# A change to a kernel

A Trainium2 kernel in raw Bass. Each change is traced through the code before it is run; then its result is given, and at the end why.

## The inputs

From the reference program:

~~~python
kernel_name = 'mk_audio_tower_d1_tok_audfeat512_r4_428c8b'
~~~

The reference program's inputs, by name, type and shape:

~~~text
x: float32 [16, 512, 128]
L0_tok_W0: float32 [128, 1024]
L0_tok_b0: float32 [128]
L0_tok_pos0: float32 [1, 127, 128]
L0_tok_W1: float32 [128, 2048]
L0_tok_b1: float32 [128]
L0_tok_pos1: float32 [1, 63, 128]
L0_tok_W2: float32 [128, 4096]
L0_tok_b2: float32 [128]
L0_tok_pos2: float32 [1, 31, 128]
L0_tok_scale_emb: float32 [3, 128]
L0_attn_w_qkv: float32 [384, 128]
L0_attn_w_agg: float32 [128, 128]
L0_attn_b_agg: float32 [128]
L0_ffn_expert_weights: float32 [1024, 2]
L0_ffn_expert_indices: int32 [1024, 2]
L0_ffn_w1: float32 [8, 128, 512]
L0_ffn_w2: float32 [8, 512, 128]
~~~

## The kernel

This version passes the check below. Parts that the changes do not touch are left out, as marked.

~~~python
from contextlib import ExitStack
import concourse.bass as bass
from concourse import mybir
F32 = mybir.dt.float32
F32R = mybir.dt.float32r
I32 = mybir.dt.int32
U32 = mybir.dt.uint32
ALU = mybir.AluOpType
ACT = mybir.ActivationFunctionType
AX_X = mybir.AxisListType.X
P = 128
BATCH, CTX = 16, 512
# ... lines 13 to 43 left out
ROUND_TILES = (3, 3, 3, 3, 3, 3, 3, 2)
ROUNDS = len(ROUND_TILES)
ROUND = max(ROUND_TILES)
TILES_BEFORE = [sum(ROUND_TILES[:n]) for n in range(ROUNDS + 1)]
# ... lines 48 to 60 left out
LATE_Z = 9
# ... lines 62 to 109 left out
def build(nc, x0, x1, wt, pos, bias, wqkv, wagg, bagg, consts, ew, ei, w1, w2, z0, out):
    with ExitStack() as ctx:
# ... lines 112 to 165 left out
        zs = sb("zs", [P, ROUND, ROW])
# ... lines 167 to 199 left out
        w1_sb = sb("w1_sb", [P, EXPERTS, FFN])
        w2_sb = sb("w2_sb", [P, EXPERTS, FC, P])
        w1_now = sb("w1_now", [P, ROUND, FFN])
        w2_now = sb("w2_now", [P, ROUND, FC, P])
        hidT = sb("hidT", [P, ROUND, FC, P])
        zsT = sb("zsT", [P, ROUND, P])
        y_sb = sb("y_sb", [P, 2, ROUND, P])
# ... lines 207 to 226 left out
        w1_in, w2_in = sem("w1_in"), sem("w2_in")
# ... lines 228 to 233 left out
        tok_done, hT_ready = sem("tok_done"), sem("hT_ready")
        h_turned, h_ready = sem("h_turned"), sem("h_ready")
        stats_ready, mv_ready = sem("stats_ready"), sem("mv_ready")
        eps_added, rstd_ready, hb_ready = sem("eps_added"), sem("rstd_ready"), sem("hb_ready")
# ... lines 238 to 258 left out
        w1_ready, w2_ready, hid_done, hidT_ready = sem("w1_ready"), sem("w2_ready"), sem("hid_done"), sem("hidT_ready")
# ... lines 260 to 265 left out
        def _(sp):
# ... lines 267 to 321 left out
            for c in range(BATCH + 1):
# ... lines 323 to 329 left out
                if 0 <= n < ROUNDS - 2:
# ... lines 331 to 341 left out
        def _(pool):
# ... lines 343 to 361 left out
            def keep_h(b):
                pool.wait_ge(z_ready, b * 2 + 2)
                if b > 3:
                    pool.wait_ge(h1_ready, b - 3)
                g.tensor_tensor(hb[:, b % 4], h_sb[:], bagg_sb[:].unsqueeze(1).to_broadcast([P, 2, P]),
                                ALU.add).then_inc(hb_ready, 1)
            def ffn_rstd(b):
                pool.wait_ge(mv2_ready, 2 * b + 2)
                g.tensor_tensor(var_eps2[:], mv2[:, :, 1], eps_t[:], ALU.add).then_inc(eps2_added, 1)
                pool.wait_ge(eps2_added, b + 1)
                g.tensor_tensor(rstd2[:], var_eps2[:], mhalf_t[:], ALU.pow).then_inc(rstd2_ready, 1)
            def two_rows(b):
                pool.wait_ge(z2_ready, 2 * b + 2)
                if b == 0:
                    pool.wait_ge(routed, 1)
                    pool.wait_ge(z_cleared, 16)
                    pool.wait_ge(pairs_ready, 1)
                z = z2[:, b % 2]
                g.tensor_copy(z[:, :, 1, 0:P], z[:, :, 0, 0:P]).then_inc(z2_twice, 1)
                ids = ids_t[:].rearrange("p (t b) k -> p t b k", t=2)
                g.tensor_copy(z[:, :, :, ID], ids[:, :, b, :]).then_inc(z2_twice, 1)
                weights = ew_sb[:].rearrange("p (t b) k -> p t b k", t=2)
                g.tensor_copy(z[:, :, :, WEIGHT], weights[:, :, b, :]).then_inc(z2_twice, 1)
                pool.wait_ge(z2_twice, 3 * b + 3)
            def scatter(b, t, k):
                n, col = ffn_rows(b, t), table(b, t) * TOP_K + k
                g.indirect_dma_start(
                    z_dram, bass.IndirectOffsetOnAxis(ap=slot_u[0:n, col:col + 1], axis=0),
                    z2[0:n, b % 2, t, k, :], None).then_inc(scattered[b % 2], 16)
            def first_scores(b, blk):
                pool.wait_ge(s1_done, 2 * b + blk + 1)
            def second_scores(b, blk):
                pool.wait_ge(s2_done, 2 * b + blk + 1)
            def scatter_y(n, i):
                if not (0 <= n < ROUNDS and i < ROUND_TILES[n]):
                    return
                if n == ROUNDS - 1:
                    pool.wait_ge(y_last, i + 1)
                else:
                    pool.wait_ge(y_ready, TILES_BEFORE[n] + i + 1)
                if i == 0:
                    pool.wait_ge(idx_ready, n + 1)
                if i:
                    pool.wait_ge(y_out[n % 2], 16 * (sum(ROUND_TILES[n % 2:n:2]) + i))
                elif n:
                    pool.wait_ge(y_out[(n - 1) % 2], 16 * sum(ROUND_TILES[(n - 1) % 2:n:2]))
                else:
                    pool.wait_ge(first_stored, 32 * FFN_B)
                at = TILES_BEFORE[n] + i
                g.indirect_dma_start(rows, bass.IndirectOffsetOnAxis(ap=idx_u[:, at:at + 1], axis=0),
                                     y_sb[:, n % 2, i, :], None, compute_op=ALU.add).then_inc(y_out[n % 2], 16)
            def fetch_w1(n, lo, hi):
                if not 0 <= n < ROUNDS:
                    return
                for i in range(lo, min(hi, ROUND_TILES[n])):
                    e = pool.value_load(te_i[0:1, TILES_BEFORE[n] + i:TILES_BEFORE[n] + i + 1],
                                        min_val=0, max_val=EXPERTS - 1)
                    if n:
                        pool.wait_ge(hid_done, TILES_BEFORE[n - 1] + i + 1)
                    g.tensor_copy(w1_now[:, i, :],
                                  w1_sb[:, bass.ds(e, 1), :].rearrange("p a f -> p (a f)")).then_inc(w1_ready, 1)
            def fetch_w2(n):
                if not 0 <= n < ROUNDS:
                    return
                for i in range(ROUND_TILES[n]):
                    e = pool.value_load(te_i[0:1, TILES_BEFORE[n] + i:TILES_BEFORE[n] + i + 1],
                                        min_val=0, max_val=EXPERTS - 1)
                    if n:
                        pool.wait_ge(y_done, n)
                    g.tensor_copy(w2_now[:, i].rearrange("p c d -> p (c d)"),
                                  w2_sb[:, bass.ds(e, 1), :, :].rearrange("p a c d -> p (a c d)")).then_inc(w2_ready, 1)
            for c in range(-2, BATCH):
                n, b = c - E0, c - 2
                if n == 0:
                    pool.wait_ge(w1_in, 16)
                    pool.wait_ge(tok_done, len(UNITS))
                    fetch_w1(0, 0, ROUND)
                paced = c < BATCH - 1
                if 0 <= b - 1 < FFN_B - 1:
                    first_scores(c, 0)
# ... lines 442 to 448 stand in the diff
                        first_scores(c, 1)
                    scatter(b, 0, 0)
                    if paced:
                        second_scores(c, 0)
                    scatter(b, 0, 1)
                    if b == FFN_B - 1:
                        scatter(b, 1, 0)
                if 0 < n <= ROUNDS and paced:
# ... lines 457 to 463 stand in the diff
                if c + 2 < BATCH:
                    stage1(c + 2)
# ... lines 466 to 478 stand in the diff
                if 0 <= c - 1 < FFN_B:
                    ffn_rstd(c - 1)
        @block.scalar
        def _(act):
            s = nc.scalar
            def h_copy(b):
                act.wait_ge(h_turned, b + 1)
                if b:
                    act.wait_ge(hb_ready, b)
                    act.wait_ge(z_ready, 2 * b)
                s.copy(h_sb[:], m_ps[:, 1, 0:2 * P].rearrange("p (t d) -> p t d", t=2)).then_inc(h_ready, 1)
            def zT_copy(b):
                act.wait_ge(z_turned, b + 1)
                s.copy(zT[:], m_ps[:, 2, 0:N]).then_inc(zT_ready, 1)
            def q_high(b):
                if b in DOUBLED:
                    act.wait_ge(q_d_ready, 2 * (b - DOUBLED[0]) + 2)
                else:
                    act.wait_ge(q_done, b + 1)
                s.copy(q_hi[:, b % 2, :, 0:N], q_src(b)).then_inc(q_hi_ready, 1)
            def k_high(b):
                act.wait_ge(k_done, b + 1)
                s.activation(k_a[:, b % 2, :, 0:N], m_ps[:, 1, 0:2 * N].rearrange("p (u n) -> p u n", u=2),
                             ACT.Copy, scale=c_sb[:, C_SGN:C_SGN + 1]).then_inc(k_hi_ready, 1)
            def exps(b, blk):
                n = TILE_N[blk]
                act.wait_ge(s2_done, 2 * b + blk + 1)
                for f in range(2):
                    s.activation(probs[0:n, blk, 2 * f:2 * f + 2].rearrange("p t u n -> p t (u n)"),
                                 s_ps[0:n, 2 * f:2 * f + 2, 0:2 * NE], ACT.Exp,
                                 scale=DH ** -0.5).then_inc(probs_ready, 1)
            def half_nmaxT_copy(b):
                act.wait_ge(max_placed, b + 1)
                s.copy(nmaxT[0:64], e_ps[0:64, 0:NE]).then_inc(max_half, 1)
            def o_raw_copy(b):
                act.wait_ge(pv_done, b + 1)
                if b:
                    act.wait_ge(o_tok_ready, b)
                s.copy(o_raw[:].rearrange("p r j i -> p r (j i)")[:, :, 0:N],
                       m_ps[:, 0, 0:2 * N].rearrange("p (r n) -> p r n", r=2)).then_inc(o_raw_ready, 1)
            def late_v_copy(b):
                act.wait_ge(v_done, b + 1)
                s.copy(v_aug[:, b % 2, :, :, 0:DH],
                       m_ps[:, 0, 0:2 * P].rearrange("p (t h d) -> p t h d", t=2, h=HEADS)).then_inc(v_ready, 1)
            def weigh_y(n):
                if not 0 <= n < ROUNDS - 1:
                    return
                act.wait_ge(y_done, n + 1)
                if n >= 2:
                    act.wait_ge(y_out[n % 2], 16 * sum(ROUND_TILES[n % 2:n:2]))
                act.wait_ge(slot_w_ready, n + 1)
                for i in range(ROUND_TILES[n]):
                    at = TILES_BEFORE[n] + i
                    s.activation(y_sb[:, n % 2, i, :], e_ps[:, i * P:(i + 1) * P], ACT.Copy,
                                 scale=slot_w[:, at:at + 1]).then_inc(y_ready, 1)
            def last_y(i):
                n, at = ROUNDS - 1, TILES_BEFORE[ROUNDS - 1] + i
                act.wait_ge(y_last_done, i + 1)
                if i == 0:
                    act.wait_ge(y_out[n % 2], 16 * sum(ROUND_TILES[n % 2:n:2]))
                    act.wait_ge(slot_w_ready, n + 1)
                s.activation(y_sb[:, n % 2, i, :], e_ps[:, i * P:(i + 1) * P], ACT.Copy,
                             scale=slot_w[:, at:at + 1]).then_inc(y_last, 1)
            def last_exps(b):
                act.wait_ge(w1_ready, N_TILES)
                for i, (banks, f, blk) in enumerate(zip(SECOND, (0, 0, 1, 1), (0, 1, 0, 1))):
                    n = TILE_N[blk]
                    if i == 2:
                        o_raw_copy(b - 1)
                    act.wait_ge(s2_done, 2 * b + i + 1)
                    s.activation(last_probs[0:n, blk, 2 * f:2 * f + 2].rearrange("p t u n -> p t (u n)"),
                                 pair_of(banks)[0:n, :, 0:2 * NE], ACT.Exp, scale=DH ** -0.5).then_inc(probs_ready, 1)
            def gelu(n, i):
                if not (0 <= n < ROUNDS and i < ROUND_TILES[n]):
                    return
                act.wait_ge(hid_done, TILES_BEFORE[n] + i + 1)
                s.activation(hidT[:, i].rearrange("p c s -> p (c s)"), e_ps[:] if i % 2 else m_ps[:, 1, :],
                             ACT.Gelu).then_inc(hidT_ready, 1)
            def load_table(func):
                s.activation(warm[func][:], c_sb[:, C_SGN:C_SGN + 1], func)
# ... lines 559 to 591 left out
            for c in range(-2, BATCH):
                n = c - E0
                experts = 0 <= n < ROUNDS
# ... lines 595 to 599 left out
                if 0 <= c + 1 < LATE_Z:
# ... lines 601 to 608 left out
                if LATE_Z <= c + 1 < BATCH:
# ... lines 610 to 631 left out
                if n == ROUNDS - 1:
# ... lines 633 to 637 left out
                if n == ROUNDS - 1:
# ... lines 639 to 644 left out
        def _(dve):
# ... lines 646 to 737 left out
            def late_h_copy(b):
                dve.wait_ge(h_turned, b + 1)
                dve.wait_ge(hb_ready, b)
# ... lines 741 to 761 left out
                dve.wait_ge(k_hi_ready, b + 1)
                unit = c_sb[:, C_SEL:C_UP].rearrange("p (u n) -> p u n", u=2)[:, :, 0:1]
                v.scalar_tensor_tensor(out=k_b[:, b % 2, :, 0:N], in0=k_a[:, b % 2, :, 0:N].bitcast(F32),
                                       scalar=c_sb[:, C_UP:C_UP + 1], in1=unit.to_broadcast([P, 2, N]),
                                       op0=ALU.mult, op1=ALU.add).then_inc(k_b_ready, 1)
            def k_low(b):
                dve.wait_ge(k_hi_ready, b + 1)
                v.scalar_tensor_tensor(out=k_a[:, b % 2, :, 0:N],
                                       in0=m_ps[:, 1, 0:2 * N].rearrange("p (u n) -> p u n", u=2),
                                       scalar=c_sb[:, C_LOW:C_LOW + 1], in1=k_a[:, b % 2, :, 0:N].bitcast(F32),
                                       op0=ALU.mult, op1=ALU.add).then_inc(k_ready, 1)
            def v_copy(b):
                dve.wait_ge(v_done, b + 1)
                if b < 2:
                    dve.wait_ge(pads_set, 2)
                v.tensor_copy(v_aug[:, b % 2, :, :, 0:DH],
                              m_ps[:, 0, 0:2 * P].rearrange("p (t h d) -> p t h d", t=2, h=HEADS)).then_inc(v_ready, 1)
            def maxima(b, blk):
                n = TILE_N[blk]
                dve.wait_ge(s1_done, 2 * b + blk + 1)
                for f in range(2):
                    src = s_ps[0:n, 2 * f:2 * f + 2, 0:2 * NE].rearrange("p t (u n) -> p t u n", u=2)[:, :, :, 0:N]
                    v.tensor_reduce(nmax[0:n, blk, 2 * f:2 * f + 2, DH:DH + 2], src, AX_X, ALU.max,
                                    negate=True).then_inc(max_ready, 1)
            def last_maxima(b):
                for i, (banks, f, blk) in enumerate(zip(FIRSTS, (0, 0, 1, 1), (0, 1, 0, 1))):
                    n = TILE_N[blk]
                    dve.wait_ge(s1_done, 2 * b + i + 1)
                    src = pair_of(banks)[0:n, :, 0:2 * NE].rearrange("p t (u n) -> p t u n", u=2)[:, :, :, 0:N]
                    v.tensor_reduce(nmax[0:n, blk, 2 * f:2 * f + 2, DH:DH + 2], src, AX_X, ALU.max,
                                    negate=True).then_inc(max_ready, 1)
            def take_max(b):
                dve.wait_ge(max_placed, b + 1)
                v.scalar_tensor_tensor(out=q_lo[:, b % 2, :, 0:N], in0=q_lo[:, b % 2, :, 0:N].bitcast(F32),
                                       scalar=c_sb[:, C_UP:C_UP + 1],
                                       in1=m_ps[:, 2, 0:N].unsqueeze(1).to_broadcast([P, 2, N]),
                                       op0=ALU.mult, op1=ALU.add).then_inc(max_in, 1)
            def nmaxT_copy(b):
                dve.wait_ge(max_placed, b + 2)
                v.tensor_copy(nmaxT[64:P], e_ps[64:P, 0:NE]).then_inc(nmaxT_ready, 1)
            def turn(b):
                dve.wait_ge(o_raw_ready, b + 1)
                v.transpose(o_tok[:].rearrange("p r j i -> p (r j i)"),
                            o_raw[:].rearrange("p r j i -> p (r j i)")).then_inc(o_tok_ready, 1)
            def norm(b):
                dve.wait_ge(o_tok_ready, b + 1)
                v.reciprocal(rden[:], o_tok[:, :, :, DH]).then_inc(rden_ready, 1)
                dve.wait_ge(rden_ready, b + 1)
                v.tensor_tensor(o_sb[:].rearrange("p j r d -> p r j d"), o_tok[:, :, :, 0:DH],
                                rden[:].unsqueeze(3).to_broadcast([P, 2, NB, DH]), ALU.mult).then_inc(o_ready, 1)
                dve.wait_ge(o_ready, b + 1)
                if b:
                    dve.wait_ge(agg_done, b)
                v.transpose(o_T[:], o_sb[:].rearrange("p j r d -> p (j r d)")).then_inc(oT_ready, 1)
            def residual(b):
                dve.wait_ge(agg_done, b + 1)
                dve.wait_ge(hb_ready, b + 1)
                if b < FFN_B:
                    dst = h1k[:, b]
                else:
                    dst = h1[:, b % 2]
                    if b - 2 >= FFN_B:
                        dve.wait_ge(stored[b % 2], 32 * ((b - FFN_B) // 2))
                src = e_ps[:, 2 * P:4 * P] if b == BATCH - 2 else m_ps[:, 2, 0:2 * P]
                v.tensor_tensor(dst, src.rearrange("p (t d) -> p t d", t=2), hb[:, b % 4], ALU.add).then_inc(h1_ready, 1)
            def last_pads(b):
                dve.wait_ge(o_raw_ready, b)
                dve.wait_ge(probs_ready, 4 * b + 1)
                v.memset(m_ps[:, 0:2, N:32 * NB], 1.0).then_inc(pads_set, 1)
            def last_norm(b):
                for r in range(2):
                    dve.wait_ge(pv_done, b + 1 + r)
                    v.transpose(o_tok[:, r].rearrange("p j i -> p (j i)"), m_ps[:, r, 0:32 * NB]).then_inc(o_tok_ready, 1)
                    dve.wait_ge(o_tok_ready, b + 1 + r)
                    v.reciprocal(rden[:, r], o_tok[:, r, :, DH]).then_inc(rden_ready, 1)
                    dve.wait_ge(rden_ready, b + 1 + r)
                    v.tensor_tensor(o_sb[:, :, r, :], o_tok[:, r, :, 0:DH],
                                    rden[:, r].unsqueeze(2).to_broadcast([P, NB, DH]), ALU.mult).then_inc(o_ready, 1)
                dve.wait_ge(o_ready, b + 2)
                dve.wait_ge(agg_done, b)
# ... lines 842 to 847 stand in the diff
                    v.tensor_tensor(h1[0:n, b % 2, t, :], s_ps[0:n, t, 0:P], hb[0:n, b % 4, t, :],
                                    ALU.add).then_inc(h1_ready, 1)
            def ffn_stats(b):
                dve.wait_ge(h1_ready, b + 1)
                for t in range(2):
                    v.bn_stats(stats2[:, t, :], h1k[:, b, t, :]).then_inc(stats2_ready, 1)
                dve.wait_ge(stats2_ready, 2 * b + 2)
                for t in range(2):
                    v.bn_aggr(mv2[:, t, :], stats2[:, t, :]).then_inc(mv2_ready, 1)
            def ffn_z(b):
                dve.wait_ge(rstd2_ready, b + 1)
                if b >= 2:
                    dve.wait_ge(scattered[b % 2], 16 * TOP_K * 2 * (b // 2))
                for t in range(2):
                    v.tensor_scalar(z2[:, b % 2, t, 0, 0:P], h1k[:, b, t, :], mv2[:, t, 0:1], rstd2[:, t:t + 1],
                                    ALU.subtract, ALU.mult).then_inc(z2_ready, 1)
            def zsT_evac(n):
                if not 0 <= n < ROUNDS:
                    return
                m = ROUND_TILES[n]
                dve.wait_ge(zs_turned, n + 1)
                v.tensor_copy(zsT[:, 0:m, :].rearrange("p i s -> p (i s)"), e_ps[:, 0:m * P]).then_inc(zsT_ready, 1)
            def slots_of(n):
                if not 0 <= n < ROUNDS:
                    return
                m = ROUND_TILES[n]
                v.tensor_copy(slot_w[:, TILES_BEFORE[n]:TILES_BEFORE[n + 1]], zs[:, 0:m, WEIGHT]).then_inc(slot_w_ready, 1)
                v.tensor_scalar(idx_u[:, TILES_BEFORE[n]:TILES_BEFORE[n + 1]], zs[:, 0:m, ID], c_sb[:, C_FREE:C_FREE + 1], None,
                                ALU.min).then_inc(idx_ready, 1)
            lo_x(0)
            lo_x(1)
            lo_w(0)
            lo_w(1)
            lo_x(2)
            lo_x(3)
            lo_w(2)
            lo_w(3)
            lo_x(4)
            lo_x(5)
            lo_w(4)
            lo_w(5)
            lo_w(6)
            lo_w(7)
            prepare_comb()
            hT_evac(0)
            prepare_consts()
            route_onehot()
            hT_evac(1)
            route_ahead()
            route_tiles()
            hT_evac(2)
            for c in range(-2, BATCH + 1):
                n = c - E0
                if (c - 1, 1) in UNIT_ENDS:
                    hT_evac(UNIT_ENDS[(c - 1, 1)])
                if c == BATCH - 1:
                    last_maxima(c)
                elif 0 <= c < BATCH:
                    maxima(c, 0)
                if c == 0:
                    v_copy(0)
                    lo_x(7)
                if 0 <= c - 2 < FFN_B:
                    ffn_z(c - 2)
                if n == 0:
                    zsT_evac(0)
                    slots_of(0)
                if c + 1 >= LATE_Z and c + 1 < BATCH:
                    ln_z(c + 1)
                if 0 <= c < BATCH - 1:
                    maxima(c, 1)
                if c == BATCH:
                    last_norm(c - 1)
                    residual(c - 2)
                    last_residual(c - 1)
                    continue
                if c == BATCH - 1:
                    nmaxT_copy(c)
                elif c >= 0:
                    take_max(c)
# ... lines 928 to 959 left out
                if c + 2 < min(LATE_Z, BATCH):
# ... lines 961 to 977 left out
        def _(pe):
# ... lines 979 to 1027 left out
            def h_turn(b):
# ... lines 1029 to 1032 left out
                if 0 <= n < ROUNDS:
# ... lines 1034 to 1207 left out
            def zs_turn(n):
                if not 0 <= n < ROUNDS:
# ... lines 1210 to 1219 left out
            def hidden(n, i):
                if not (0 <= n < ROUNDS and i < ROUND_TILES[n]):
# ... lines 1222 to 1235 left out
            def down(n, lo, hi):
                if not 0 <= n < ROUNDS:
                    return
                for i in range(lo, min(hi, ROUND_TILES[n])):
                    pe.wait_ge(w2_ready, TILES_BEFORE[n] + i + 1)
                    if i == 0:
                        pe.wait_ge(hidT_ready, TILES_BEFORE[n + 1])
                        pe.wait_ge(zsT_ready, min(n + 2, ROUNDS))
                    elif n == ROUNDS - 1:
# ... lines 1245 to 1249 left out
                    if n == ROUNDS - 1:
# ... lines 1251 to 1272 left out
            def last_cycle(b):
                s1_pair(b, 0)
                s1_pair(b, 1)
                down(ROUNDS - 1, 1, ROUND)
# ... lines 1277 to 1296 left out
            for c in range(-2, BATCH):
# ... lines 1298 to 1305 left out
                if ahead1 and c + 1 < LATE_Z:
# ... lines 1307 to 1314 left out
                if ahead1 and c + 1 >= LATE_Z:
# ... lines 1316 to 1342 left out
                down(n, 0, 1 if n == ROUNDS - 1 else 2)
# ... lines 1344 to 1349 left out
                if n < ROUNDS - 1:
                    down(n, 2, ROUND)
# ... lines 1352 to 1418 left out
~~~

## The check

Each version is built for the chip and then run in the instruction-level simulator with its race detector on. The run must end, and the outputs must be finite and agree with the reference within bounds. A version can fail by a data race, a semaphore race, a deadlock, NaN or inf, wrong values, a read of memory that it has not written, or a refusal by the build. The simulator fills memory that was never written with NaN and refuses most reads of bytes that still belong to an earlier tile.

## Change 1, to the kernel above

~~~diff
--- before.py
+++ after.py
@@ -442,7 +442,14 @@
                     scatter(b - 1, 1, 1)
                 if n == 0:
                     pool.wait_ge(w2_in, 16)
+                if n > 0:
+                    fetch_w1(n, 2, ROUND)
                 fetch_w2(n)
+                if LATE_Z <= c + 1 < BATCH:
+                    keep_h(c + 1)
+                if n >= 0:
+                    fetch_w1(n + 1, 0, 1)
+                scatter_y(n - 2, 2)
                 if 0 <= b < FFN_B:
                     two_rows(b)
                     if paced:
@@ -457,7 +464,7 @@
                     first_scores(c, 1)
                 scatter_y(n - 1, 0)
                 if n >= 0:
-                    fetch_w1(n + 1, 0, 2)
+                    fetch_w1(n + 1, 1, 2)
                 if 0 < n <= ROUNDS and paced:
                     second_scores(c, 0)
                 scatter_y(n - 1, 1)
@@ -466,13 +473,8 @@
                 if b == FFN_B - 1:
                     second_scores(c, 1)
                     scatter(b, 1, 1)
-                if c + 2 < BATCH:
+                if c + 2 < LATE_Z:
                     keep_h(c + 2)
-                if n >= 0:
-                    fetch_w1(n + 1, 2, ROUND)
-                if 0 < n <= ROUNDS and paced:
-                    second_scores(c, 1)
-                scatter_y(n - 1, 2)
                 if 0 <= b < FFN_B - 1:
                     second_scores(c, 1)
                     scatter(b, 1, 0)
@@ -842,6 +844,7 @@
                 v.transpose(o_T[:], o_sb[:].rearrange("p j r d -> p (j r d)")).then_inc(oT_ready, 1)
             def last_residual(b):
                 dve.wait_ge(stored[b % 2], 32 * ((b - FFN_B) // 2))
+                dve.wait_ge(hb_ready, b + 1)
                 for t in range(2):
                     n = TILE_N[t]
                     dve.wait_ge(agg_done, b + 1 + t)
~~~

### Trace

1. Hunks in order.
 - Hunk 1 (Pool loop) adds `fetch_w1(n, 2, ROUND)` for n > 0 ahead of `fetch_w2(n)`, then `keep_h(c + 1)` for `LATE_Z <= c + 1 < BATCH`, `fetch_w1(n + 1, 0, 1)` and `scatter_y(n - 2, 2)`. It touches w1_now, hb, y_sb, `rows`, and w1_ready, hb_ready, y_out.
 - Hunk 2 narrows `fetch_w1(n + 1, 0, 2)` to `(1, 2)`.
 - Hunk 3 limits the late `keep_h(c + 2)` to `c + 2 < LATE_Z`. It removes `fetch_w1(n + 1, 2, ROUND)`, a `second_scores(c, 1)` wait and `scatter_y(n - 1, 2)`.
 - Hunk 4 adds `dve.wait_ge(hb_ready, b + 1)` in `last_residual`.

2. The value of E0. The line defining it is left out. The Pool loop ends at c = 15 and is printed whole, and the passing code must scatter round 7 by `scatter_y(n - 1, 0)`. So n - 1 = 7 is reached at c = 15 at the latest. The `n <= ROUNDS` test and the last-cycle call `down(ROUNDS - 1, 1, ROUND)` fit E0 = 7, hence n = c - 7 and n = 8 at c = 15.

3. Is every `keep_h(b)` still issued once, in order? The old code ran c = -2..13 for b = 0..15. The new late site runs c = -2..6 for b = 0..8, and the new early site runs c = 8..14 for b = 9..15. Cycle 7 issues none. The sequence is 0..15, each once, so hb_ready still reaches b + 1 after `keep_h(b)` and 16 in total.

4. Are all w1 tiles fetched once, in w1_ready order? Round 0 comes whole at n = 0 by `fetch_w1(0, 0, ROUND)`, and `if n > 0` keeps tile 2 from being repeated there. Round 1: tiles 0 and 1 in cycle n = 0, tile 2 at the head of n = 1. Round 4: tiles 0 and 1 in n = 3, tile 2 in n = 4. Round 7: `min(3, 2)` gives two tiles, both in n = 6, and none in n = 7. The total is 23, so `act.wait_ge(w1_ready, N_TILES)` in `last_exps` is met once cycle 13 has run.

5. Is w1_now overwritten too early? Each copy of a round after round 0 waits `hid_done >= TILES_BEFORE[n - 1] + i + 1`. For round 1 tile 2 this is 3, the third hidden product of round 0. That wait moved with its copy, so the write after read remains ordered.

6. Are all y tiles scattered? Round m now sends tiles 0 and 1 in cycle m + 1 and tile 2 in cycle m + 2, ahead of `scatter_y(m + 1, 0)` in that same cycle. First trip: n = 2 sends (0, 2), waiting y_ready 3 and y_out[0] >= 32. Next, (1, 0) waits y_out[0] >= 48, which (0, 2) completes. Middle: n = 5 sends (3, 2), with y_out[1] >= 16 * (3 + 2) = 80. Last: c = 15 sends (6, 2), with y_out[0] >= 16 * (9 + 2) = 176, then (7, 0) waits y_out[0] >= 192. At n = 9 nothing would be owed, since round 7 has two tiles. The accumulating DMAs remain one at a time through full completion counts, as the Trainium skill's DMA page requires for accumulates on the same bytes.

7. Does a y_sb half get rewritten under the delayed scatter? `weigh_y(n)` waits `y_out[n % 2] >= 16 * sum(ROUND_TILES[n % 2:n:2])`; for n = 2 that is 48, which includes (0, 2). `last_y(0)` waits y_out[1] >= 144, rounds 1, 3 and 5. The buffer is safe, but this makes ScalarE depend on a scatter that now issues later, so a cycle must be sought.

8. Deadlock through that wait. `scatter_y(n - 2, 2)` in cycle n stands after `fetch_w1(n, 2, ROUND)`, `fetch_w2(n)`, `keep_h(c + 1)` and `fetch_w1(n + 1, 0, 1)`. The last needs hid_done for (n, 0). `weigh_y(n)` also needs `y_done >= n + 1`, the end of `down(n)`, and down waits `hidT_ready >= TILES_BEFORE[n + 1]`, thus after hidden (n, 0). So hidden (n, 0) comes before `weigh_y(n)` regardless. Hidden (n, 1) may need `weigh_y(n - 1)` to have freed e_ps, which needs scatter (n - 3, 2), one Pool cycle back. The chain descends and does not close.

9. Deadlock through `keep_h`. It now follows `fetch_w2(n)`, which waits `y_done >= n`. For c = 8 that is down of round 0. The consumers of `hb_ready >= 10` are the h copy of batch 10 and `residual(9)`. In the old code `keep_h(9)` also waited `z_ready >= 20`, and `ln_z(9)` is issued by VectorE at c = 8 (`if c + 1 >= LATE_Z`), after `maxima(8, 0)`. Anything that waits for `keep_h(9)` therefore already lay behind VectorE's cycle 8. `down(0)` belongs to TensorE's cycle 7 and needs zsT_ready 2, hidT and w2, none of which can sit behind batch 10's h copy without hanging the old code too. The positions of the h copies and of `zsT_evac(n + 1)` are in left-out lines; the argument uses only the old dependency on z_ready.

10. Did the old position of `keep_h` protect the stage 1 scratch? `stage1` is left out, but its semaphores (mv_ready, eps_added, rstd_ready) suggest a single rstd, to be rewritten only after `ln_z` has read it. The old order had `keep_h(9)`, with its z_ready wait, before `stage1(10)`. New cycle 8: `keep_h(9)` is in hunk 1, and `stage1(c + 2)` = `stage1(10)` stands after hunk 2. The order is retained. At c = 7, `stage1(9)` still follows `keep_h(8)` of cycle 6; at c = 13, `stage1(15)` follows `keep_h(14)`.

11. h_sb and hb hazards. `keep_h(b)` reads h_sb after `z_ready >= 2b + 2`. The next writer waits: `act.wait_ge(hb_ready, b)` in `h_copy` and `dve.wait_ge(hb_ready, b)` in `late_h_copy`, explicitly, not through Pool's position. Slot hb[b % 4]: `keep_h(9)` rewrites slot 1 after `h1_ready >= 6`, so `residual(5)` has read it. `keep_h(15)` rewrites slot 3 after h1_ready 12, `residual(11)`. For b = 15 the reader `last_residual` carries no other printed hb wait, but hunk 4's wait for 16 now orders it, and `keep_h(15)` in cycle 14 gives that value.

12. The removed `second_scores(c, 1)` in cycles c >= 8. It waits only on s2_done. The Pool writes to w1_now, w2_now, hb and `rows` that follow it each have their own wait: hid_done, y_done, z_ready with h1_ready, y_ready (y_last for the last round) with y_out. Pool touches no score bank or probs in the printed lines. `scatter_y(n - 1, 0)` still waits idx_ready and `first_stored` for the first.

13. Operand legality and Pool neighbours. All moved instructions are the same ops, with no PSUM operand. The Trainium skill's GPSIMD page warns that successive Pool instructions do not synchronise the cores; the moved neighbours write w1_now, w2_now and hb, and none reads another's output. The value_load count is unchanged.

14. Weighing. Counts, order and buffer lifetimes hold. The riskiest new access is the later write of hb and read of h_sb in `keep_h(c + 1)`, closed by `pool.wait_ge(z_ready, b * 2 + 2)`, the hb_ready waits of the h copies and the new wait in `last_residual`. The residual risk is a hang or a hidden transitive dependency in left-out lines. The forecast is a pass.

Verdict before the run: it passes the check (chance of passing: 87 in 100).

### Result

The version passed the check.

## Why change 1 passed

A near version failed with a data race:

~~~text
RaceCondition: Single-core race (core 0)
READ(w1_sb) without proper synchronization with prior op WRITE(w1_sb) that updates w1_in to 16, but this READ only waited on w1_in >= 0. The prior op is SDMA packets on HWDGE queue of SP (qSPDynamicHW) engines 0,1,2,3,4,5,6,7,8,9,10,11,12,13,14,15 (#25 on engine 0).
Prior Instruction I-78 :  SP DMACopy wait:S[tok_done]>=5 out=[dt.float32@w1_sb_set:[[4096, 128], [512, 8], [1, 512]]] in=[dt.float32@w1_set:[[512, 128], [65536, 8], [1, 512]]] queue=qSPDynamicHW mode=Copy oob_is_err=True cce_op=AluOpType.bypass single_packet=False ant_dge_precooked=True  update:S[w1_in]+=16
[cut]
~~~

From that version to this one:

~~~diff
--- before.py
+++ after.py
@@ -448,5 +448,6 @@
                 if LATE_Z <= c + 1 < BATCH:
                     keep_h(c + 1)
-                fetch_w1(n + 1, 0, 1)
+                if n >= 0:
+                    fetch_w1(n + 1, 0, 1)
                 scatter_y(n - 2, 2)
                 if 0 <= b < FFN_B:
@@ -844,4 +845,5 @@
             def last_residual(b):
                 dve.wait_ge(stored[b % 2], 32 * ((b - FFN_B) // 2))
+                dve.wait_ge(hb_ready, b + 1)
                 for t in range(2):
                     n = TILE_N[t]
~~~

The easiest place to break was the single-tile fetch inserted early in the Pool loop. At n = -1, `fetch_w1(n + 1, 0, 1)` becomes `fetch_w1(0, 0, 1)`. Its test `if not 0 <= n < ROUNDS` lets round 0 through, and `if n:` skips the only wait inside it. The load of w1_sb is awaited by `pool.wait_ge(w1_in, 16)`, which stands under `if n == 0:`, one cycle later. Pool would therefore copy from w1_sb with no wait on w1_in.

The near version made that unguarded call. Its message reports a READ of w1_sb that "only waited on w1_in >= 0" against the SP DMACopy I-78, which raises w1_in to 16. The reading instruction is cut off, so naming it as this fetch is likely, not printed. `if n >= 0:` removes the trip: the first early fetch is `fetch_w1(1, 0, 1)` at n = 0, after the wait in program order. The rule, that a read of DMA-filled memory needs the full increment, comes from the message and from the DMA page of the Trainium skill.

The other differing line, `dve.wait_ge(hb_ready, b + 1)`, orders the last hb read explicitly; the message does not speak of it, and its absence alone is not run.

On a chip. No chip run of this version is shown, and a pass in the simulator leaves that open.

The trace in hindsight. The forecast was right. The fetch counts of step 4 (23 tiles), the scatter thresholds of step 6 (32, 48, 80, 176, 192) and those of step 7 (48, 144) recompute.

The trace missed the weak place, though. Step 1 lists `fetch_w1(n + 1, 0, 1)` without its `if n >= 0:`, and step 4 relies on round 0 coming whole at n = 0 without trying n = -1. Step 14 ranks `keep_h` first instead. Step 11 does close the hb read correctly.

E0 = 7 in step 2 is inferred; steps 8, 9 and 10 rest partly on left-out lines. The pass settles their doubts about a hang or scratch overwrite for the simulator only.

To carry over. When a software-pipelined fetch for round n + 1 moves earlier in its loop, run the trip n = -1: check that a guard keeps round 0 from being fetched before the wait on the load of its source.
